# A change to a kernel

A Trainium2 kernel in Tile for eight cores. Each change is traced through the code before it is run; then its result is given, and at the end why.

## The inputs

From the reference program:

~~~python
kernel_name = 'mk_adaln_d1_jaxref_r4_11f3d8'
~~~

The reference program's inputs, by name, type and shape, before any split over the cores:

~~~text
L0_attn_hidden_states: bfloat16 [4, 1024, 512]
L0_attn_q_w: bfloat16 [512, 512]
L0_attn_q_b: bfloat16 [512]
L0_attn_k_w: bfloat16 [32, 512]
L0_attn_k_b: bfloat16 [32]
L0_attn_v_w: bfloat16 [32, 512]
L0_attn_v_b: bfloat16 [32]
L0_attn_o_w: bfloat16 [512, 512]
L0_attn_o_b: bfloat16 [512]
L0_ffn_SU_ug: bfloat16 [512]
L0_ffn_SU_dp: bfloat16 [2048]
L0_ffn_Wscale_ug: bfloat16 [4096]
L0_ffn_Wscale_dp: bfloat16 [512]
L0_ffn_W_up: bfloat16 [2048, 512]
L0_ffn_W_gate: bfloat16 [2048, 512]
L0_ffn_W_down: bfloat16 [512, 2048]
L0_c: bfloat16 [4, 512]
L0_wmod: bfloat16 [512, 3072]
~~~

## The kernel

This version passes the check below. Parts that the changes do not touch are left out, as marked.

~~~python
import math
from contextlib import ExitStack
from itertools import chain
import ml_dtypes
import numpy as np
import concourse.bass as bass
from concourse import mybir
from concourse.libnrt import ArmIdentity
from concourse.replica_groups import get_dma_mask_from_physical
BF = mybir.dt.bfloat16
F32 = mybir.dt.float32
AF = mybir.ActivationFunctionType
OP = mybir.AluOpType
AX = mybir.AxisListType
def input_shard_spec():
    ab = ("core_a", "core_b")
    abh = ("core_a", "core_b", "hbm")
    return {
        "L0_attn_hidden_states": (ab, None, None),
        "L0_wmod": (None, abh),
        "L0_ffn_W_up": (abh, None),
        "L0_ffn_W_gate": (abh, None),
        "L0_ffn_W_down": (abh, None),
    }
def _had(n):
    h = np.array([[1.0]])
    while h.shape[0] < n:
        h = np.block([[h, h], [h, -h]])
    return h
def _consts():
    ident = np.eye(128)
# ... lines 32 to 47 left out
def _flags():
    f = np.zeros((2, 128, 4))
    for p in range(2):
        for s in range(4):
            f[p, :, s] = 1.0 if (s % 2 == 1) == (p == 0) else 0.0
    return f.astype(ml_dtypes.bfloat16)
PLACE = {ArmIdentity(k, n=128).logical: ArmIdentity(k, n=128).pa for k in range(128)}
def _route(arm, rank):
    to = PLACE[arm.logical - arm.logical % 8 + rank]
    return to, get_dma_mask_from_physical(arm.pa.phys, to.phys)
def _arrivals(arm):
    first = arm.logical - arm.logical % 8
    return sum(bin(get_dma_mask_from_physical(PLACE[first + r].phys, PLACE[first].phys)).count("1") for r in range(1, 8))
RC_MIN, RC_MAX = 1e-30, 1e20
OWN = ([0, 3, 4, 7], [1, 2, 5, 6])
def kernel(tc, ins, outs):
    nc = tc.nc
    x_in = ins["L0_attn_hidden_states"]
    out = outs[0]
    pid = nc.partition_id()
    par = pid % 2
# ... lines 69 to 77 left out
    ):
        slow = []
        def mm(name, dtype=F32, shape=None):
            if slow:
                return PS.tile(shape or [128, 512], dtype, name=name, tag="ps")
            return PM.tile(shape or [128, 512], dtype, name=name, tag="mm")
        cst = P.tile([128, 640], BF, name="cst")
        ident = cst[:, 0:128]
# ... lines 86 to 89 left out
        crow = P.tile([4, 512], BF, name="crow")
        wm = P.tile([128, 4, 384], BF, name="wm")
        xo = P.tile([128, 4, 512], BF, name="xo")
        xt = P.tile([128, 4, 512], BF, name="xt", tag="txt")
        kvw = P.tile([64, 512], BF, name="kvw")
        qw = P.tile([128, 4, 512], BF, name="qw", tag="t4")
        NR = 65
        rows = P.tile([NR, 128], BF, name="rows")
        vbr = P.tile([1, 32], BF, name="vbr")
        flg = P.tile([128, 4], BF, name="flg")
        raw = P.tile([128, 3, 8, 128], BF, name="raw", tag="t6")
        ow = P.tile([128, 4, 512], BF, name="ow")
        modx = P.tile([128, 8, 8], F32, name="modx")
        wug = [P.tile([128, 8, 2, 4, 128], BF, name=f"wug{h}") for h in range(2)]
        wdn = P.tile([128, 8, 16, 64], BF, name="wdn")
        gat = [P.tile([128, 8, 512], BF, name=f"gat{s}") for s in range(3)]
        gat3 = [P.tile([128, 8, 256], BF, name=f"gat3{c}") for c in range(2)]
        cc = stack.enter_context(tc.collective(
            replica_groups=[list(range(8))],
            shared_outs=[modx[:], wug[0][:], wug[1][:], wdn[:]] + [g[:] for g in gat + gat3], sems=8))
        stack.enter_context(tc.manual_schedule(engines={
            mybir.EngineType.PE, mybir.EngineType.Activation, mybir.EngineType.DVE,
            mybir.EngineType.Pool, mybir.EngineType.SP}))
        ones = P.tile([128, 128], BF, name="ones")
        nc.vector.memset(ones[:], 1.0)
        warm = P.tile([128, 8], F32, name="warm")
        nc.scalar.activation(warm[:], ones[:, 0:8], AF.Tanh)
        mine_mod = P.tile([128, 8, 8], F32, name="mine_mod")
        nc.vector.memset(mine_mod[:], 0.0)
        vx = P.tile([128, 8, 33], BF, name="vx")
        vm = P.tile([128, 4, 33], BF, name="vm")
        nc.vector.memset(vx[:, :, 32:33], 1.0)
        mhalf = P.tile([128, 4], F32, name="mhalf")
        nc.vector.memset(mhalf[:], -0.5)
        own_t = [par, 3 - par, par + 4, 7 - par]
        oth_t = [1 - par, par + 2, 5 - par, par + 6]
        nc.sync.dma_start(out=crow[:], in_=ins["L0_c"][:, :])
        nc.sync.dma_start(out=cst[:], in_=cst_d[:, :])
        for s in range(4):
# ... lines 129 to 133 left out
        def raw_src(n):
            return ins[n][:, :].flatten().rearrange("(g q p) -> q g p", q=128, p=128)
# ... lines 136 to 142 left out
        nc.gpsimd.dma_start(out=rows[64:65, :].rearrange("o (g n) -> o g n", g=4),
                            in_=kb_row.unsqueeze(1).to_broadcast([1, 4, 32]))
        nc.sync.dma_start(out=vbr[:], in_=ins["L0_attn_v_b"].rearrange("(o n) -> o n", o=1))
        for s in range(4):
            nc.sync.dma_start(out=xt[:, s, :], in_=x_in[0, bass.ds(oth_t[s] * 128, 128), :])
# ... lines 148 to 153 left out
        class LN:
            def __init__(self, n):
                self.n = n
                self.mv = W.tile([128, 4, 2], F32, name="mv", bufs=3)
                self.rs = W.tile([128, 4], F32, name="rs", bufs=3)
                self.nm = W.tile([128, 4], F32, name="nm", bufs=3)
            def stat(self, i, src):
                st = W.tile([128, 6], F32, name="st", bufs=4)
                nc.vector.bn_stats(st[:], src)
                nc.vector.bn_aggr(self.mv[:, i, :], st[:])
            def root(self, a, b):
                ve = W.tile([128, 4], F32, name="ve", bufs=3)
                nc.vector.tensor_scalar(ve[:, a:b], self.mv[:, a:b, 1], 1e-5, 0.0, OP.add, OP.add)
                nc.gpsimd.tensor_tensor(out=self.rs[:, a:b], in0=ve[:, a:b], in1=mhalf[:, a:b], op=OP.pow)
            def neg(self, a, b):
                nc.vector.scalar_tensor_tensor(self.nm[:, a:b], self.mv[:, a:b, 0], -1.0, self.rs[:, a:b],
                                               OP.mult, OP.mult)
            def act(self, i, dst, src):
                nc.scalar.activation(dst, src, AF.Identity, bias=self.nm[:, i:i + 1], scale=self.rs[:, i:i + 1])
            def pool(self, i, dst, src):
                nc.gpsimd.tensor_scalar(dst, src, self.mv[:, i, 0:1], self.rs[:, i:i + 1], OP.subtract, OP.mult)
            def dve(self, i, dst, src):
                nc.vector.tensor_scalar(dst, src, self.mv[:, i, 0:1], self.rs[:, i:i + 1], OP.subtract, OP.mult)
        def heat(n):
            dum = mm("dum")
            for _ in range(n):
                nc.tensor.matmul(dum[:], ones[:], cst[:, 0:512], start=True, stop=True)
        mine_dn = P.tile([128, 16, 64], BF, name="mine_dn")
        mine_ug = [P.tile([128, 2, 4, 128], BF, name=f"mine_ug{h}") for h in range(2)]
        def prep_ug(h):
            s1s = []
            for i in range(2):
                p1 = mm("p1", shape=[128, 4, 128])
                for g in range(4):
                    nc.tensor.matmul(p1[:, g, :], raw[:, i, 4 * h + g, :], a4, start=True, stop=True)
                s1 = W.tile([128, 4, 4, 32], BF, name="s1")
                s1v, p1v = s1[:].rearrange("p c g i -> p g c i"), p1[:].rearrange("p g (c i) -> p g c i", c=4)
                if i == 0:
                    nc.scalar.copy(s1v, p1v)
                else:
                    nc.vector.tensor_copy(out=s1v, in_=p1v)
                s1s.append(s1)
                yield
            for i in range(2):
                p2 = mm("p2", shape=[128, 4, 128])
                nc.tensor.matmul(p2[:], h128, s1s[i][:], start=True, stop=True)
                nc.vector.tensor_tensor(out=mine_ug[h][:, i, :, :], in0=p2[:],
                                        in1=sus[:, 0:4].unsqueeze(2).to_broadcast([128, 4, 128]), op=OP.mult)
                if i == 0:
                    yield
            inc = cc.remote_dma_broadcast_einops(
                wug[h][:].rearrange("p r a c n -> p r (a c n)"), mine_ug[h][:].rearrange("p a c n -> p (a c n)"),
                remote_sem=cc.sems[1 + h], repeat="R p f -> S p R f")
            cc.wait_inc(cc.sems[1 + h], inc, acquire=[wug[h][:]])
            yield
        def prep_dn():
            s1s = []
            for g4 in range(2):
                p1 = mm("p1", shape=[128, 4, 128])
                for g in range(4):
                    nc.tensor.matmul(p1[:, g, :], raw[:, 2, 4 * g4 + g, :], a16, start=True, stop=True)
                s1 = W.tile([128, 4, 128], BF, name="s1")
                nc.vector.tensor_copy(out=s1[:], in_=p1[:])
                s1s.append(s1)
                yield
            for g4 in range(2):
                p3 = mm("p3", shape=[128, 4, 16, 8])
                nc.tensor.matmul(p3[:], h128, s1s[g4][:], start=True, stop=True)
                nc.vector.tensor_tensor(
                    out=mine_dn[:].rearrange("p c (g d) -> p g c d", d=8)[:, 4 * g4:4 * g4 + 4, :, :],
                    in0=p3[:],
                    in1=sus[:, 4:20].unsqueeze(1).unsqueeze(3).to_broadcast([128, 4, 16, 8]), op=OP.mult)
                if g4 == 0:
                    yield
            inc = cc.remote_dma_broadcast_einops(
                wdn[:].rearrange("p r c n -> p r (c n)"), mine_dn[:].rearrange("p c n -> p (c n)"),
                remote_sem=cc.sems[3], repeat="R p f -> S p R f")
            cc.wait_inc(cc.sems[3], inc, acquire=[wdn[:]])
            yield
        qT = P.tile([128, 4, 512], BF, name="qT")
        kT = P.tile([128, 1024], BF, name="kT")
        kTz = P.tile([128, 4, 1024], BF, name="kTz")
        nc.vector.memset(kTz[:], 0.0)
        def xn_t(half, ss, pts=None):
            pts = pts or [PS.tile([128, 2, 512], BF, name="pth", tag="ps") if half == 0 else mm("pth", BF, [128, 2, 512])
                          for _ in range(2)]
            for s in ss:
                for c in range(4):
                    nc.tensor.transpose(pts[c // 2][:, c % 2, 128 * s:128 * s + 128],
                                        xn[:, 4 * half + s, 128 * c:128 * c + 128], ident)
            return pts
        def h_evac(half, pts, act, c0=0, c1=512):
            for ch in range(4):
                dst, src = hT[:, ch, 512 * half + c0:512 * half + c1], pts[ch // 2][:, ch % 2, c0:c1]
                if (ch < 2) == act:
                    if act:
                        nc.scalar.activation(dst, src, AF.Identity, bias=modc[:, SA + ch:SA + ch + 1],
                                             scale=modc[:, CA + ch:CA + ch + 1])
                    else:
                        nc.vector.tensor_scalar(dst, src, modc[:, CA + ch:CA + ch + 1],
                                                modc[:, SA + ch:SA + ch + 1], OP.mult, OP.add)
        def k_proj(c0, c1):
            cs = slice(c0, c1)
            pkk = PA.tile([128, c1 - c0], F32, name="pkk", tag="pa")
            for k in range(4):
                nc.tensor.matmul(pkk[:], kwT[:, k, :, :], hT[:, k, cs], start=(k == 0), stop=(k == 3))
            nc.vector.tensor_scalar(kT[:, cs], pkk[:], cols[:, KB:KB + 1], 0.0, OP.add, OP.add)
            yield
            for g in range(4):
                nc.vector.tensor_copy(out=kTz[32 * g:32 * g + 32, g, cs], in_=kT[32 * g:32 * g + 32, cs])
            yield
        def v_proj(half):
            pv = PA.tile([128, 4, 32], F32, name="pv", tag="pa")
            for s in range(4):
                for k in range(4):
                    t0 = 512 * half + 128 * s
                    nc.tensor.matmul(pv[:, s, :], hT[:, k, t0:t0 + 128], vwT[:, k, :], start=(k == 0), stop=(k == 3))
            nc.vector.tensor_tensor(out=vx[:, 4 * half:4 * half + 4, 0:32], in0=pv[:],
                                    in1=vbb[:].unsqueeze(1).to_broadcast([128, 4, 32]), op=OP.add)
        def q_proj(c0):
            for f in range(4):
                pq = mm("pq", shape=[128, 256])
                for k in range(4):
                    nc.tensor.matmul(pq[:], qwT[:, k, 128 * f:128 * f + 128], hT[:, k, c0:c0 + 256],
                                     start=(k == 0), stop=(k == 3))
                if f % 2 or c0:
                    nc.vector.tensor_scalar(qT[:, f, c0:c0 + 256], pq[:], cols[:, f:f + 1], 0.0, OP.add, OP.add)
                else:
                    nc.scalar.activation(qT[:, f, c0:c0 + 256], pq[:], AF.Identity, bias=cols[:, f:f + 1], scale=1.0)
                if f % 2:
                    yield
        gob = P.tile([128, 512], BF, name="gob")
        gb = P.tile([128, 512], F32, name="gb")
        woT = P.tile([128, 4, 512], BF, name="woT", tag="t4")
        xr = P.tile([128, 4, 512], BF, name="xr")
        def row_bcast(e, dst):
            dgs = []
            for o in range(4):
                dg = W.tile([128, 128], BF, name="dg", bufs=4)
                nc.gpsimd.tensor_scalar(dg[:], ident, brow[:, e, o:o + 1], 0.0, OP.mult, OP.add)
                dgs.append(dg)
            yield
            pb = mm("pb")
            for o in range(4):
                nc.tensor.matmul(pb[:, 128 * o:128 * o + 128], ones[:], dgs[o][:], start=True, stop=True)
            nc.vector.tensor_copy(out=dst[:], in_=pb[:])
            yield
        def xr_steps():
            for s in range(4):
                nc.gpsimd.tensor_tensor(out=xr[:, s, :], in0=xo[:, s, :], in1=gob[:], op=OP.add)
                yield
        def wo_steps():
            for o in range(4):
                nc.gpsimd.tensor_scalar(ow[:, o, :], ow[:, o, :], gates[:, 0, o:o + 1], 0.0, OP.mult, OP.add)
            yield
            for k in range(4):
                pt = mm("pto", BF, [128, 1024])
                for o in range(4):
                    nc.tensor.transpose(pt[:, 128 * o:128 * o + 128], ow[:, o, 128 * k:128 * k + 128], ident)
                nc.vector.tensor_copy(out=woT[:, k, :], in_=pt[:, 0:512])
                yield
        gates = P.tile([128, 2, 4], F32, name="gates")
        sgh = P.tile([128, 16], F32, name="sgh")
        wprod = P.tile([128, 16], F32, name="wprod")
        brow = P.tile([128, 2, 4], F32, name="brow")
        modc = P.tile([128, 24], F32, name="modc")
        SA, CA, GA, SB, CB, GB = (4 * v for v in range(6))
        QB, SUG, SDP, OB, WSD, WSU, WSG, KB = 0, 4, 8, 24, 28, 32, 48, 64
# ... lines 322 to 324 left out
        cth = P.tile([128, 4, 4], F32, name="cth")
        nc.scalar.activation(cth[:], pcT[:], AF.Tanh, scale=0.5)
        csT = P.tile([128, 4, 4, 2], BF, name="csT")
# ... lines 328 to 330 left out
        xn = P.tile([128, 8, 512], BF, name="xn", tag="t8a")
        hT = P.tile([128, 4, 1024], BF, name="hT", tag="t8b")
        lo, lt = LN(4), LN(4)
        lo.stat(0, xo[:, 0, :])
        lo.stat(1, xo[:, 1, :])
        lo.root(0, 2)
# ... lines 337 to 345 left out
        inc = cc.remote_dma_broadcast_einops(modx[:], mine_mod[:], remote_sem=cc.sems[0],
                                             rearrange="R p S f -> S p R f")
        cc.wait_inc(cc.sems[0], inc, acquire=[modx[:]])
        lo.dve(0, xn[:, 0, :], xo[:, 0, :])
        lo.dve(1, xn[:, 1, :], xo[:, 1, :])
        lo.dve(2, xn[:, 2, :], xo[:, 2, :])
        lo.dve(3, xn[:, 3, :], xo[:, 3, :])
        qwT = P.tile([128, 4, 512], BF, name="qwT")
        kwT = P.tile([128, 4, 4, 32], BF, name="kwT")
        vwT = P.tile([128, 4, 32], BF, name="vwT")
        def qw_t(k, act):
            pt = mm("ptq", BF, [128, 1024])
            for o in range(4):
                nc.tensor.transpose(pt[:, 128 * o:128 * o + 128], qw[:, o, 128 * k:128 * k + 128], ident)
            if act:
                nc.scalar.copy(qwT[:, k, :], pt[:, 0:512])
            else:
                nc.vector.tensor_copy(out=qwT[:, k, :], in_=pt[:, 0:512])
# ... lines 364 to 366 left out
        cols = P.tile([128, NR], F32, name="cols")
        pvb = PA.tile([128, 32], F32, name="pvb", tag="pa")
        nc.tensor.matmul(pvb[:], ones[0:1, :], vbr[:], start=True, stop=True)
        vbb = P.tile([128, 32], F32, name="vbb")
        nc.vector.tensor_copy(out=cols[:], in_=prow[:, 0:NR])
        nc.vector.tensor_copy(out=vbb[:], in_=pvb[:])
        qw_t(0, True)
        pts = xn_t(0, range(0, 2))
        qw_t(1, True)
        pk = mm("pk", BF, [128, 1024])
        for k in range(4):
            nc.tensor.transpose(pk[:, 64 * k:64 * k + 64], kvw[:, 128 * k:128 * k + 128], ident[0:64, 0:64])
        pkv = pk[:, 0:256].rearrange("p (k t f) -> p k t f", k=4, t=2)
        nc.scalar.copy(kwT[:], pkv[:, :, 0, :].unsqueeze(2).to_broadcast([128, 4, 4, 32]))
        nc.scalar.copy(vwT[:], pkv[:, :, 1, :])
        xn_t(0, range(2, 4), pts)
        lt.stat(0, xt[:, 0, :])
        nc.vector.tensor_copy(out=modc[:].rearrange("p (r j) -> p r j", j=3), in_=modx[:, :, 0:3])
        for v in (CA, CB):
            nc.vector.tensor_scalar(modc[:, v:v + 4], modc[:, v:v + 4], 1.0, 0.0, OP.add, OP.add)
        h_evac(0, pts, True, 0, 256)
        h_evac(0, pts, False, 0, 256)
        qw_t(2, False)
        qw_t(3, False)
        h_evac(0, pts, True, 256, 512)
        h_evac(0, pts, False, 256, 512)
        sus = P.tile([128, 20], F32, name="sus")
        nc.vector.tensor_scalar(sus[:, 0:4], cols[:, SUG:SUG + 4], 1.0 / math.sqrt(512.0), 0.0, OP.mult, OP.add)
        nc.vector.tensor_scalar(sus[:, 4:20], cols[:, SDP:SDP + 16], 1.0 / math.sqrt(2048.0), 0.0, OP.mult, OP.add)
        G = nc.gpsimd
        for e, v in enumerate((GA, GB)):
            sg = W.tile([128, 4], F32, name="sg4")
            G.tensor_scalar(sg[:], modc[:, v:v + 4], 0.0, 0.0, OP.is_ge, OP.add)
            mg = W.tile([128, 4], F32, name="mg4")
            G.tensor_scalar(mg[:], modc[:, v:v + 4], 0.25, 0.0, OP.max, OP.add)
            ml = W.tile([128, 4], F32, name="ml4")
# ... lines 403 to 408 left out
        ug0, ug1, pdn, wo = prep_ug(0), prep_ug(1), prep_dn(), wo_steps()
        ro, rb, xrs = row_bcast(0, gob), row_bcast(1, gb), xr_steps()
        for _ in k_proj(0, 256):
            pass
        for _ in q_proj(0):
            pass
        next(ro)
        for s in range(1, 4):
            lt.stat(s, xt[:, s, :])
            if s % 2:
                lt.root(s - 1, s + 1)
        for s in range(4):
            lt.dve(s, xn[:, 4 + s, :], xt[:, s, :])
        def kv_other():
            v_proj(0)
            yield
            pts = xn_t(1, range(4))
            yield
            h_evac(1, pts, True)
            h_evac(1, pts, False)
            yield
            kp = k_proj(512, 1024)
            next(kp)
            yield
            next(kp)
            yield
        def kv_rest():
            v_proj(1)
            yield
            nc.gpsimd.tensor_tensor(out=vm[:], in0=vx[:, 4:8, :],
                                    in1=flg[:].unsqueeze(2).to_broadcast([128, 4, 33]), op=OP.mult)
            nc.vector.tensor_scalar(sgh[:], cols[:, WSG:WSG + 16], 0.5, 0.0, OP.mult, OP.add)
            nc.vector.tensor_tensor(out=wprod[:], in0=sgh[:], in1=cols[:, WSU:WSU + 16], op=OP.mult)
            yield
        scale = 1.0 / math.sqrt(32.0)
        t8a = P.tile([128, 2, 4, 512], BF, name="t8a", tag="t8a")
        attn = t8a[:, 0, :, :]
        xn2 = t8a[:, 1, :, :]
        x1 = P.tile([128, 4, 512], BF, name="x1", tag="t8b")
        units = []
        for s in range(4):
            for gp in range(2):
                blocks = [("o", s), ("t", s)] + [(w, j) for j in range(s) for w in ("o", "t")]
                for b, (kind, j) in enumerate(blocks):
                    units.append((s, gp, kind, j, b == 0, b == len(blocks) - 1))
        EARLY = 6
        order = [0, 2, 4, 6, 8, 10, 1, 3, 5, 7, 9, 11] + list(range(12, len(units)))
        pTe = P.tile([128, EARLY, 8, 128], BF, name="pTe", tag="t16")
        avo = [0, 1, 2, 3, 4, 6, 5, 7, 8, 10, 9, 11] + list(range(12, len(units)))
        for i, un in enumerate(units):
            if un[4] and i >= 12:
                avo[i], avo[i + 1] = i + 1, i
        avpos = {u: (units[i][4], units[i][5]) for i, u in enumerate(avo)}
        avs = {7: [0], 8: [1], 9: [2, 3], 10: [4, 6, 5], 11: [7], 12: [8, 10, 9], 13: [11]}
        for i in range(12, len(units)):
            avs.setdefault(i + 2, []).append(avo[i])
        qTs_of = []
        def q_swap():
            qTs_of.append(P.tile([128, 4, 256], BF, name="qTs", tag="txt"))
            for a in (0, 64):
                nc.gpsimd.tensor_copy(out=qTs_of[0][a:a + 64, :, :], in_=qT[64 - a:128 - a, :, 256:512])
                yield
        ps_of, pt_of, pa_of = {}, {}, {}
        rcs = P.tile([128, 8, 8, 1], F32, name="rcs")
        def qk(i):
            s, gp, kind, j, first, last = units[i]
            ps = PS.tile([128, 2, 4, 128], F32, name="ps", tag="ps")
            kc = 128 * j + (512 if kind == "t" else 0)
            for u in range(2):
                g = 2 * gp + u
                if s or kind == "o":
                    nc.tensor.matmul(ps[:, u, :, :], kTz[:, g, kc:kc + 128], qT[:, :, 128 * s:128 * s + 128],
                                     start=True, stop=True)
                else:
                    r = 32 * g
                    nc.tensor.matmul(ps[:, u, :, :], kT[r:r + 32, kc:kc + 128],
                                     qT[r:r + 32, :, 128 * s:128 * s + 128], start=True, stop=True)
            ps_of[i] = ps
        def qk4(a):
            for i in (a, a + 1):
                ps_of[i] = PS.tile([128, 2, 4, 128], F32, name="ps", tag="ps")
            for i in (a, a + 1):
                s, gp, kind, j, first, last = units[i]
                kc = 128 * j + (512 if kind == "t" else 0)
                for u in range(2):
                    if i == a:
                        r, q = 64 * gp + 32 * u, qT[:, :, 128 * s:128 * s + 128]
                    else:
                        r, q = 64 * (1 - gp) + 32 * u, qTs_of[0][:, :, 128 * (s - 2):128 * (s - 2) + 128]
                    nc.tensor.matmul(ps_of[i][:, u, :, :], kT[r:r + 32, kc:kc + 128], q[r:r + 32],
                                     start=True, stop=True)
        def ex(i):
            s, gp, kind, j, first, last = units[i]
            if order.index(i) < EARLY:
                pT = pTe[:, order.index(i), :, :]
            else:
                pT = W.tile([128, 8, 128], BF, name="pT", bufs=5)
            nc.scalar.activation(pT[:], ps_of.pop(i)[:].rearrange("p u f q -> p (u f) q"), AF.Exp, scale=scale)
            if kind == "o" and j == s:
                nc.gpsimd.affine_select(out=pT[:], in_=pT[:], pattern=[[0, 8], [1, 128]], compare_op=OP.is_ge,
                                        fill=0.0, base=0, channel_multiplier=-1)
            pt_of[i] = pT
        def av(i):
            s, gp, kind, j, first, last = units[i]
            first, last = avpos[i]
            if first:
                pa_of[0] = PA.tile([128, 8, 33], F32, name="pa", tag="pa")
            pa, pT = pa_of[0], pt_of.pop(i)
            v = vx[:, j, :] if kind == "o" else (vm[:, j, :] if j == s else vx[:, 4 + j, :])
            for e in range(8):
                nc.tensor.matmul(pa[:, e, :], pT[:, e, :], v, start=(first and e == 0), stop=(last and e == 7),
                                 skip_group_check=True)
            if last:
                rc = rcs[:, 2 * s + gp, :, :]
                nc.vector.reciprocal(rc, pa[:, :, 32:33])
                for u in range(2):
                    nc.vector.tensor_tensor(
                        out=attn[:, s, :].rearrange("p (f g d) -> p g f d", g=4, d=32)[:, 2 * gp + u],
                        in0=pa[:, 4 * u:4 * u + 4, 0:32],
                        in1=rc[:, 4 * u:4 * u + 4, :].to_broadcast([128, 4, 32]), op=OP.mult)
        good = P.tile([1, 1], mybir.dt.int32, name="good")
        def range_check():
            ge = P.tile([128, 64], F32, name="ge")
# ... lines 532 to 534 left out
            cnt = P.tile([128, 1], F32, name="cnt")
            nc.vector.tensor_reduce(out=cnt[:], in_=ge[:], axis=AX.X, op=OP.add)
            cntb = P.tile([128, 1], BF, name="cntb")
# ... lines 538 to 543 left out
        def slow_attention():
            cau = P.tile([128, 128], F32, name="cau")
# ... lines 546 to 548 left out
            flb = P.tile([128, 4], F32, name="flb")
            nc.vector.tensor_scalar(flb[:], flg[:], -1.0, 1e30, OP.add, OP.mult)
            for s in range(4):
                n = 128 * (s + 1)
                for h in range(16):
                    f, r = h // 4, 32 * (h % 4)
                    sc = P.tile([128, 2, 512], F32, name="sc", tag="t6")
                    for t in range(2):
                        px = mm("px")
                        nc.tensor.matmul(px[:, 0:n], qT[r:r + 32, f, 128 * s:128 * s + 128],
                                         kT[r:r + 32, 512 * t:512 * t + n], start=True, stop=True)
# ... lines 560 to 566 left out
                    mx = W.tile([128, 1], F32, name="mx")
                    nc.vector.tensor_reduce(out=mx[:], in_=sc[:, :, 0:n], axis=AX.XY, op=OP.max)
                    nc.vector.tensor_scalar(mx[:], mx[:], -scale, 0.0, OP.mult, OP.add)
                    pq = W.tile([128, 2, 512], BF, name="pq2", bufs=1)
# ... lines 571 to 575 left out
                    pT = W.tile([128, 8, 128], BF, name="pT", bufs=5)
# ... lines 577 to 579 left out
                    for j in range(s + 1):
                        for t in range(2):
                            nc.tensor.matmul(pa[:, 0:33], pT[:, 4 * t + j, :], vx[:, 4 * t + j, :],
                                             start=(j == 0 and t == 0), stop=(j == s and t == 1))
                    rx = W.tile([128, 1], F32, name="rx")
                    nc.vector.reciprocal(rx[:], pa[:, 32:33])
                    nc.vector.tensor_scalar(attn[:, s, 32 * h:32 * h + 32], pa[:, 0:32], rx[:], 0.0, OP.mult, OP.add)
        h2Ta = P.tile([128, 2, 4, 256], BF, name="h2Ta")
        def o_steps(s):
            pt = mm("pta", BF, [128, 1024])
            for k in range(4):
                nc.tensor.transpose(pt[:, 128 * k:128 * k + 128], attn[:, s, 128 * k:128 * k + 128], ident)
            aT = W.tile([128, 4, 128], BF, name="aT")
            nc.vector.tensor_copy(out=aT[:].rearrange("p k q -> p (k q)"), in_=pt[:, 0:512])
            yield
            po = mm("po")
            for k in range(4):
                nc.tensor.matmul(po[:], aT[:, k, :], woT[:, k, :], start=(k == 0), stop=(k == 3))
            nc.vector.tensor_tensor(out=x1[:, s, :], in0=po[:], in1=xr[:, s, :], op=OP.add)
            l = LN(1)
            l.stat(0, x1[:, s, :])
            l.root(0, 1)
            yield
            l.dve(0, xn2[:, s, :], x1[:, s, :])
            yield
            pt = mm("pt2", BF, [128, 4, 128])
            for k in range(4):
                nc.tensor.transpose(pt[:, k, :], xn2[:, s, 128 * k:128 * k + 128], ident)
            yield
            for k in range(4):
                nc.vector.tensor_scalar(h2Ta[:, s // 2, k, 128 * (s % 2):128 * (s % 2) + 128], pt[:, k, :],
                                        modc[:, CB + k:CB + k + 1], modc[:, SB + k:SB + k + 1], OP.mult, OP.add)
            yield
        gTa_of = []
        def gta(half, m, c0, c1):
            if not gTa_of:
                gTa_of.append(P.tile([128, 2, 16, 256], BF, name="gTa", tag="t16"))
            return gTa_of[0][:, half, m, c0:c1]
        def up_steps(half, c0=0, c1=256):
            n = c1 - c0
            for mi in range(16):
                r, hf = mi % 8, mi // 8
                m = 2 * r + hf
                if half and mi % 5 < 2:
                    pf = PS.tile([128, 2, n], F32, name="pfs", tag="ps")
                else:
                    pf = mm("pf", shape=[128, 2, n])
                for a in (1, 0):
                    for k in range(4):
                        nc.tensor.matmul(pf[:, a, :], wug[hf][:, r, a, k, :], h2Ta[:, half, k, c0:c1],
                                         start=(k == 0), stop=(k == 3))
                th = W.tile([128, n], F32, name="th", bufs=3)
                nc.scalar.activation(th[:], pf[:, 1, :], AF.Tanh, scale=sgh[:, m:m + 1])
                z = W.tile([128, n], BF, name="z", bufs=3)
                nc.vector.scalar_tensor_tensor(z[:], th[:], 1.0, pf[:, 1, :], OP.add, OP.mult)
                nc.vector.scalar_tensor_tensor(gta(half, m, c0, c1), pf[:, 0, :], wprod[:, m:m + 1], z[:],
                                               OP.mult, OP.mult)
                yield
        pd_of = {}
        def down(s):
            if not slow:
                pd_of[s] = mm("pd")
            for c in range(16):
                nc.tensor.matmul(pd_of[s][:], gta(s // 2, c, 128 * (s % 2), 128 * (s % 2) + 128), wdn[:, :, c, :],
                                 start=(c == 0), stop=(c == 15))
        def final(s):
            fin = gat[s][:, 0, :]
            nc.vector.tensor_tensor(out=fin, in0=pd_of[s][:], in1=gb[:], op=OP.mult)
            nc.vector.tensor_tensor(out=fin, in0=fin, in1=x1[:, s, :], op=OP.add)
        def store(dst, s, a, b):
            for p in range(2):
                t = OWN[p][s]
                nc.sync.dma_start(
                    out=out[:, 128 * t:128 * t + 128, a:b].rearrange("b p d -> p b d"),
                    in_=dst[:].rearrange("q (b t) d -> q t b d", t=2)[:, p, :, :])
        def gather(sem, parts):
            for arm in tc.SwitchCoreId([mybir.EngineType.Pool, mybir.EngineType.SP], n=128):
                rank = arm.logical % 8
                if rank:
                    to, mask = _route(arm, 0)
                    for dst, *_ in parts:
                        cc.remote_dma(dst[:, rank, :], dst[:, 0, :], remote_sem=cc.sems[sem], pid=to.pnc,
                                      routing_id=to.rid, dma_engine_mask=mask)
                else:
                    cc.wait_inc(cc.sems[sem], len(parts) * _arrivals(arm), acquire=[p[0][:, 1:8, :] for p in parts])
                    for part in parts:
                        store(*part)
# ... lines 667 to 669 left out
        ko, kv, qs, q2 = kv_other(), kv_rest(), q_swap(), q_proj(256)
        kb = k_proj(256, 512)
        plan = {
            1: [ko], 2: [ko], 3: [ko], 4: [ko, q2], 5: [ko, kv, kv, q2, kb], 6: [kb, wo, ug0], 7: [ug0, qs], 8: [ro, qs],
            9: [ug0, xrs], 10: [ug0, wo, xrs], 11: [wo, wo, o[0], xrs], 12: [wo, ug1, xrs], 13: [o[0]],
            14: [o[1], ug1], 15: [o[1]], 16: [o[0], ug1], 17: [o[0], o[0], o[1], ug1],
            19: [o[1], o[1]], 22: [pdn], 23: [pdn], 24: [pdn], 25: [pdn], 27: [rb], 30: [rb],
# ... lines 677 to 682 left out
        PAIR = 18
        def fill(rate):
            fill.acc += rate
            while fill.acc >= 1:
                next(ups, None)
                fill.acc -= 1
        fill.acc = 0.0
# ... lines 690 to 698 left out
        qk4(PAIR)
# ... lines 700 to 715 left out
        for _ in ups:
# ... lines 717 to 720 left out
        E = mybir.EngineType
# ... lines 722 to 744 left out
        for _ in up_steps(1, 0, 128):
# ... lines 746 to 749 left out
        for _ in up_steps(1, 128, 256):
            pass
        for h in range(2):
            pd = PS.tile([128, 256], F32, name="pdh", tag="ps")
# ... lines 754 to 761 left out
~~~

## The check

Each version is built for the chip and then run in the instruction-level simulator with its race detector on. The run must end, and the outputs must be finite and agree with the reference within bounds. A version can fail by a data race, a semaphore race, a deadlock, NaN or inf, wrong values, a read of memory that it has not written, or a refusal by the build. The simulator fills memory that was never written with NaN and refuses most reads of bytes that still belong to an earlier tile. Tile gives a tile its slot at its first write; tiles of one tag take their slots in the order in which the code first writes them, while other ready work may be reordered; a deadlock over slots is found when the kernel is built.

## Change 1, to the kernel above

~~~diff
--- before.py
+++ after.py
@@ -90,7 +90,6 @@
         crow = P.tile([4, 512], BF, name="crow")
         wm = P.tile([128, 4, 384], BF, name="wm")
         xo = P.tile([128, 4, 512], BF, name="xo")
-        xt = P.tile([128, 4, 512], BF, name="xt", tag="txt")
         kvw = P.tile([64, 512], BF, name="kvw")
         qw = P.tile([128, 4, 512], BF, name="qw", tag="t4")
         NR = 65
@@ -104,9 +103,13 @@
         wdn = P.tile([128, 8, 16, 64], BF, name="wdn")
         gat = [P.tile([128, 8, 512], BF, name=f"gat{s}") for s in range(3)]
         gat3 = [P.tile([128, 8, 256], BF, name=f"gat3{c}") for c in range(2)]
+        kTt = [P.tile([128, 512], BF, name=f"kT{t}") for t in range(2)]
+        kTzt = [P.tile([128, 4, 512], BF, name=f"kTz{t}") for t in range(2)]
+        vxt = [P.tile([128, 4, 33], BF, name=f"vx{t}") for t in range(2)]
         cc = stack.enter_context(tc.collective(
             replica_groups=[list(range(8))],
-            shared_outs=[modx[:], wug[0][:], wug[1][:], wdn[:]] + [g[:] for g in gat + gat3], sems=8))
+            shared_outs=[modx[:], wug[0][:], wug[1][:], wdn[:], kTt[1][:], kTzt[1][:], vxt[1][:]]
+            + [g[:] for g in gat + gat3], sems=10))
         stack.enter_context(tc.manual_schedule(engines={
             mybir.EngineType.PE, mybir.EngineType.Activation, mybir.EngineType.DVE,
             mybir.EngineType.Pool, mybir.EngineType.SP}))
@@ -116,13 +119,11 @@
         nc.scalar.activation(warm[:], ones[:, 0:8], AF.Tanh)
         mine_mod = P.tile([128, 8, 8], F32, name="mine_mod")
         nc.vector.memset(mine_mod[:], 0.0)
-        vx = P.tile([128, 8, 33], BF, name="vx")
         vm = P.tile([128, 4, 33], BF, name="vm")
-        nc.vector.memset(vx[:, :, 32:33], 1.0)
+        nc.vector.memset(vxt[0][:, :, 32:33], 1.0)
         mhalf = P.tile([128, 4], F32, name="mhalf")
         nc.vector.memset(mhalf[:], -0.5)
         own_t = [par, 3 - par, par + 4, 7 - par]
-        oth_t = [1 - par, par + 2, 5 - par, par + 6]
         nc.sync.dma_start(out=crow[:], in_=ins["L0_c"][:, :])
         nc.sync.dma_start(out=cst[:], in_=cst_d[:, :])
         for s in range(4):
@@ -143,8 +144,6 @@
         nc.gpsimd.dma_start(out=rows[64:65, :].rearrange("o (g n) -> o g n", g=4),
                             in_=kb_row.unsqueeze(1).to_broadcast([1, 4, 32]))
         nc.sync.dma_start(out=vbr[:], in_=ins["L0_attn_v_b"].rearrange("(o n) -> o n", o=1))
-        for s in range(4):
-            nc.sync.dma_start(out=xt[:, s, :], in_=x_in[0, bass.ds(oth_t[s] * 128, 128), :])
         for h in range(2):
             for i, n in enumerate(("L0_ffn_W_up", "L0_ffn_W_gate")):
                 nc.sync.dma_start(out=raw[:, i, 4 * h:4 * h + 4, :], in_=raw_src(n)[:, 4 * h:4 * h + 4, :])
@@ -231,20 +230,18 @@
             cc.wait_inc(cc.sems[3], inc, acquire=[wdn[:]])
             yield
         qT = P.tile([128, 4, 512], BF, name="qT")
-        kT = P.tile([128, 1024], BF, name="kT")
-        kTz = P.tile([128, 4, 1024], BF, name="kTz")
-        nc.vector.memset(kTz[:], 0.0)
-        def xn_t(half, ss, pts=None):
-            pts = pts or [PS.tile([128, 2, 512], BF, name="pth", tag="ps") if half == 0 else mm("pth", BF, [128, 2, 512])
-                          for _ in range(2)]
+        nc.vector.memset(kTzt[1][:], 0.0)
+        nc.vector.memset(kTzt[0][:], 0.0)
+        def xn_t(ss, pts=None):
+            pts = pts or [PS.tile([128, 2, 512], BF, name="pth", tag="ps") for _ in range(2)]
             for s in ss:
                 for c in range(4):
                     nc.tensor.transpose(pts[c // 2][:, c % 2, 128 * s:128 * s + 128],
-                                        xn[:, 4 * half + s, 128 * c:128 * c + 128], ident)
+                                        xn[:, s, 128 * c:128 * c + 128], ident)
             return pts
-        def h_evac(half, pts, act, c0=0, c1=512):
+        def h_evac(pts, act, c0, c1):
             for ch in range(4):
-                dst, src = hT[:, ch, 512 * half + c0:512 * half + c1], pts[ch // 2][:, ch % 2, c0:c1]
+                dst, src = hT[:, ch, c0:c1], pts[ch // 2][:, ch % 2, c0:c1]
                 if (ch < 2) == act:
                     if act:
                         nc.scalar.activation(dst, src, AF.Identity, bias=modc[:, SA + ch:SA + ch + 1],
@@ -252,24 +249,36 @@
                     else:
                         nc.vector.tensor_scalar(dst, src, modc[:, CA + ch:CA + ch + 1],
                                                 modc[:, SA + ch:SA + ch + 1], OP.mult, OP.add)
-        def k_proj(c0, c1):
-            cs = slice(c0, c1)
-            pkk = PA.tile([128, c1 - c0], F32, name="pkk", tag="pa")
-            for k in range(4):
-                nc.tensor.matmul(pkk[:], kwT[:, k, :, :], hT[:, k, cs], start=(k == 0), stop=(k == 3))
-            nc.vector.tensor_scalar(kT[:, cs], pkk[:], cols[:, KB:KB + 1], 0.0, OP.add, OP.add)
-            yield
-            for g in range(4):
-                nc.vector.tensor_copy(out=kTz[32 * g:32 * g + 32, g, cs], in_=kT[32 * g:32 * g + 32, cs])
-            yield
-        def v_proj(half):
-            pv = PA.tile([128, 4, 32], F32, name="pv", tag="pa")
+        def k_proj():
+            pkk = PA.tile([128, 512], F32, name="pkk", tag="pa")
+            for c0 in (0, 256):
+                cs = slice(c0, c0 + 256)
+                for k in range(4):
+                    nc.tensor.matmul(pkk[:, cs], kwT[:, k, :, :], hT[:, k, cs], start=(k == 0), stop=(k == 3))
+                if c0:
+                    nc.scalar.activation(kTt[0][:, cs], pkk[:, cs], AF.Identity, bias=cols[:, KB:KB + 1], scale=1.0)
+                else:
+                    nc.vector.tensor_scalar(kTt[0][:, cs], pkk[:, cs], cols[:, KB:KB + 1], 0.0, OP.add, OP.add)
+        def to_sibling(sem, pairs):
+            for arm in tc.SwitchCoreId([mybir.EngineType.Pool], n=128):
+                to, mask = _route(arm, arm.logical % 8 ^ 1)
+                for d, a in pairs:
+                    cc.remote_dma(d, a, remote_sem=cc.sems[sem], pid=to.pnc, routing_id=to.rid, dma_engine_mask=mask)
+                inc = len(pairs) * bin(mask).count("1")
+            return inc
+        def v_proj():
+            pv = mm("pv", shape=[128, 4, 32])
             for s in range(4):
                 for k in range(4):
-                    t0 = 512 * half + 128 * s
-                    nc.tensor.matmul(pv[:, s, :], hT[:, k, t0:t0 + 128], vwT[:, k, :], start=(k == 0), stop=(k == 3))
-            nc.vector.tensor_tensor(out=vx[:, 4 * half:4 * half + 4, 0:32], in0=pv[:],
+                    nc.tensor.matmul(pv[:, s, :], hT[:, k, 128 * s:128 * s + 128], vwT[:, k, :],
+                                     start=(k == 0), stop=(k == 3))
+            nc.vector.tensor_tensor(out=vxt[0][:, :, 0:32], in0=pv[:],
                                     in1=vbb[:].unsqueeze(1).to_broadcast([128, 4, 32]), op=OP.add)
+        def kz():
+            for g in range(4):
+                nc.vector.tensor_copy(out=kTzt[0][32 * g:32 * g + 32, g, :], in_=kTt[0][32 * g:32 * g + 32, :])
+                if g % 2:
+                    yield
         def q_proj(c0):
             for f in range(4):
                 pq = mm("pq", shape=[128, 256])
@@ -328,9 +337,9 @@
         nc.vector.scalar_tensor_tensor(csT[:], cth[:].unsqueeze(3).to_broadcast([128, 4, 4, 2]), 1.0,
                                        pcT[:].unsqueeze(3).to_broadcast([128, 4, 4, 2]), OP.add, OP.mult)
         heat(8)
-        xn = P.tile([128, 8, 512], BF, name="xn", tag="t8a")
-        hT = P.tile([128, 4, 1024], BF, name="hT", tag="t8b")
-        lo, lt = LN(4), LN(4)
+        xn = P.tile([128, 4, 512], BF, name="xn", tag="t8a")
+        hT = P.tile([128, 4, 512], BF, name="hT", tag="t8b")
+        lo = LN(4)
         lo.stat(0, xo[:, 0, :])
         lo.stat(1, xo[:, 1, :])
         lo.root(0, 2)
@@ -371,7 +380,7 @@
         nc.vector.tensor_copy(out=cols[:], in_=prow[:, 0:NR])
         nc.vector.tensor_copy(out=vbb[:], in_=pvb[:])
         qw_t(0, True)
-        pts = xn_t(0, range(0, 2))
+        pts = xn_t(range(0, 2))
         qw_t(1, True)
         pk = mm("pk", BF, [128, 1024])
         for k in range(4):
@@ -379,17 +388,16 @@
         pkv = pk[:, 0:256].rearrange("p (k t f) -> p k t f", k=4, t=2)
         nc.scalar.copy(kwT[:], pkv[:, :, 0, :].unsqueeze(2).to_broadcast([128, 4, 4, 32]))
         nc.scalar.copy(vwT[:], pkv[:, :, 1, :])
-        xn_t(0, range(2, 4), pts)
-        lt.stat(0, xt[:, 0, :])
+        xn_t(range(2, 4), pts)
         nc.vector.tensor_copy(out=modc[:].rearrange("p (r j) -> p r j", j=3), in_=modx[:, :, 0:3])
         for v in (CA, CB):
             nc.vector.tensor_scalar(modc[:, v:v + 4], modc[:, v:v + 4], 1.0, 0.0, OP.add, OP.add)
-        h_evac(0, pts, True, 0, 256)
-        h_evac(0, pts, False, 0, 256)
+        for c in (0, 256):
+            h_evac(pts, True, c, c + 256)
+            h_evac(pts, False, c, c + 256)
         qw_t(2, False)
         qw_t(3, False)
-        h_evac(0, pts, True, 256, 512)
-        h_evac(0, pts, False, 256, 512)
+        k_proj()
         sus = P.tile([128, 20], F32, name="sus")
         nc.vector.tensor_scalar(sus[:, 0:4], cols[:, SUG:SUG + 4], 1.0 / math.sqrt(512.0), 0.0, OP.mult, OP.add)
         nc.vector.tensor_scalar(sus[:, 4:20], cols[:, SDP:SDP + 16], 1.0 / math.sqrt(2048.0), 0.0, OP.mult, OP.add)
@@ -408,37 +416,19 @@
         G.tensor_tensor(out=brow[:, 1, :], in0=gates[:, 1, :], in1=cols[:, WSD:WSD + 4], op=OP.mult)
         ug0, ug1, pdn, wo = prep_ug(0), prep_ug(1), prep_dn(), wo_steps()
         ro, rb, xrs = row_bcast(0, gob), row_bcast(1, gb), xr_steps()
-        for _ in k_proj(0, 256):
-            pass
+        inc = to_sibling(8, [(kTt[1][:], kTt[0][:])] + [
+            (kTzt[1][32 * g:32 * g + 32, g, :], kTt[0][32 * g:32 * g + 32, :]) for g in range(4)])
+        cc.wait_inc(cc.sems[8], inc, acquire=[kTt[1][:], kTzt[1][:]])
         for _ in q_proj(0):
             pass
-        next(ro)
-        for s in range(1, 4):
-            lt.stat(s, xt[:, s, :])
-            if s % 2:
-                lt.root(s - 1, s + 1)
-        for s in range(4):
-            lt.dve(s, xn[:, 4 + s, :], xt[:, s, :])
-        def kv_other():
-            v_proj(0)
-            yield
-            pts = xn_t(1, range(4))
-            yield
-            h_evac(1, pts, True)
-            h_evac(1, pts, False)
-            yield
-            kp = k_proj(512, 1024)
-            next(kp)
-            yield
-            next(kp)
-            yield
-        def kv_rest():
-            v_proj(1)
-            yield
-            nc.gpsimd.tensor_tensor(out=vm[:], in0=vx[:, 4:8, :],
+        v_proj()
+        cc.wait_inc(cc.sems[9], to_sibling(9, [(vxt[1][:], vxt[0][:])]), acquire=[vxt[1][:]])
+        nc.vector.tensor_scalar(sgh[:], cols[:, WSG:WSG + 16], 0.5, 0.0, OP.mult, OP.add)
+        nc.vector.tensor_tensor(out=wprod[:], in0=sgh[:], in1=cols[:, WSU:WSU + 16], op=OP.mult)
+        kzs = kz()
+        def vms():
+            nc.gpsimd.tensor_tensor(out=vm[:], in0=vxt[1][:],
                                     in1=flg[:].unsqueeze(2).to_broadcast([128, 4, 33]), op=OP.mult)
-            nc.vector.tensor_scalar(sgh[:], cols[:, WSG:WSG + 16], 0.5, 0.0, OP.mult, OP.add)
-            nc.vector.tensor_tensor(out=wprod[:], in0=sgh[:], in1=cols[:, WSU:WSU + 16], op=OP.mult)
             yield
         scale = 1.0 / math.sqrt(32.0)
         t8a = P.tile([128, 2, 4, 512], BF, name="t8a", tag="t8a")
@@ -451,20 +441,19 @@
                 blocks = [("o", s), ("t", s)] + [(w, j) for j in range(s) for w in ("o", "t")]
                 for b, (kind, j) in enumerate(blocks):
                     units.append((s, gp, kind, j, b == 0, b == len(blocks) - 1))
-        EARLY = 6
-        order = [0, 2, 4, 6, 8, 10, 1, 3, 5, 7, 9, 11] + list(range(12, len(units)))
-        pTe = P.tile([128, EARLY, 8, 128], BF, name="pTe", tag="t16")
-        avo = [0, 1, 2, 3, 4, 6, 5, 7, 8, 10, 9, 11] + list(range(12, len(units)))
+        order = [0, 2, 1, 3] + list(range(4, len(units)))
+        avo = list(range(len(units)))
         for i, un in enumerate(units):
-            if un[4] and i >= 12:
+            if un[4] and i >= 4:
                 avo[i], avo[i + 1] = i + 1, i
         avpos = {u: (units[i][4], units[i][5]) for i, u in enumerate(avo)}
-        avs = {7: [0], 8: [1], 9: [2, 3], 10: [4, 6, 5], 11: [7], 12: [8, 10, 9], 13: [11]}
-        for i in range(12, len(units)):
+        avs = {4: [0], 5: [1, 2]}
+        avs[6] = [3]
+        for i in range(4, len(units)):
             avs.setdefault(i + 2, []).append(avo[i])
         qTs_of = []
         def q_swap():
-            qTs_of.append(P.tile([128, 4, 256], BF, name="qTs", tag="txt"))
+            qTs_of.append(P.tile([128, 4, 256], BF, name="qTs"))
             for a in (0, 64):
                 nc.gpsimd.tensor_copy(out=qTs_of[0][a:a + 64, :, :], in_=qT[64 - a:128 - a, :, 256:512])
                 yield
@@ -473,15 +462,15 @@
         def qk(i):
             s, gp, kind, j, first, last = units[i]
             ps = PS.tile([128, 2, 4, 128], F32, name="ps", tag="ps")
-            kc = 128 * j + (512 if kind == "t" else 0)
+            t, kc = int(kind == "t"), 128 * j
             for u in range(2):
                 g = 2 * gp + u
-                if s or kind == "o":
-                    nc.tensor.matmul(ps[:, u, :, :], kTz[:, g, kc:kc + 128], qT[:, :, 128 * s:128 * s + 128],
+                if s:
+                    nc.tensor.matmul(ps[:, u, :, :], kTzt[t][:, g, kc:kc + 128], qT[:, :, 128 * s:128 * s + 128],
                                      start=True, stop=True)
                 else:
                     r = 32 * g
-                    nc.tensor.matmul(ps[:, u, :, :], kT[r:r + 32, kc:kc + 128],
+                    nc.tensor.matmul(ps[:, u, :, :], kTt[t][r:r + 32, kc:kc + 128],
                                      qT[r:r + 32, :, 128 * s:128 * s + 128], start=True, stop=True)
             ps_of[i] = ps
         def qk4(a):
@@ -489,20 +478,17 @@
                 ps_of[i] = PS.tile([128, 2, 4, 128], F32, name="ps", tag="ps")
             for i in (a, a + 1):
                 s, gp, kind, j, first, last = units[i]
-                kc = 128 * j + (512 if kind == "t" else 0)
+                t, kc = int(kind == "t"), 128 * j
                 for u in range(2):
                     if i == a:
                         r, q = 64 * gp + 32 * u, qT[:, :, 128 * s:128 * s + 128]
                     else:
                         r, q = 64 * (1 - gp) + 32 * u, qTs_of[0][:, :, 128 * (s - 2):128 * (s - 2) + 128]
-                    nc.tensor.matmul(ps_of[i][:, u, :, :], kT[r:r + 32, kc:kc + 128], q[r:r + 32],
+                    nc.tensor.matmul(ps_of[i][:, u, :, :], kTt[t][r:r + 32, kc:kc + 128], q[r:r + 32],
                                      start=True, stop=True)
         def ex(i):
             s, gp, kind, j, first, last = units[i]
-            if order.index(i) < EARLY:
-                pT = pTe[:, order.index(i), :, :]
-            else:
-                pT = W.tile([128, 8, 128], BF, name="pT", bufs=5)
+            pT = W.tile([128, 8, 128], BF, name="pT", bufs=5)
             nc.scalar.activation(pT[:], ps_of.pop(i)[:].rearrange("p u f q -> p (u f) q"), AF.Exp, scale=scale)
             if kind == "o" and j == s:
                 nc.gpsimd.affine_select(out=pT[:], in_=pT[:], pattern=[[0, 8], [1, 128]], compare_op=OP.is_ge,
@@ -514,7 +500,7 @@
             if first:
                 pa_of[0] = PA.tile([128, 8, 33], F32, name="pa", tag="pa")
             pa, pT = pa_of[0], pt_of.pop(i)
-            v = vx[:, j, :] if kind == "o" else (vm[:, j, :] if j == s else vx[:, 4 + j, :])
+            v = vxt[0][:, j, :] if kind == "o" else (vm[:, j, :] if j == s else vxt[1][:, j, :])
             for e in range(8):
                 nc.tensor.matmul(pa[:, e, :], pT[:, e, :], v, start=(first and e == 0), stop=(last and e == 7),
                                  skip_group_check=True)
@@ -556,7 +542,7 @@
                     for t in range(2):
                         px = mm("px")
                         nc.tensor.matmul(px[:, 0:n], qT[r:r + 32, f, 128 * s:128 * s + 128],
-                                         kT[r:r + 32, 512 * t:512 * t + n], start=True, stop=True)
+                                         kTt[t][r:r + 32, 0:n], start=True, stop=True)
                         if s:
                             nc.vector.tensor_copy(out=sc[:, t, 0:n - 128], in_=px[:, 0:n - 128])
                         if t == 0:
@@ -579,7 +565,7 @@
                     pa = mm("pax")
                     for j in range(s + 1):
                         for t in range(2):
-                            nc.tensor.matmul(pa[:, 0:33], pT[:, 4 * t + j, :], vx[:, 4 * t + j, :],
+                            nc.tensor.matmul(pa[:, 0:33], pT[:, 4 * t + j, :], vxt[t][:, j, :],
                                              start=(j == 0 and t == 0), stop=(j == s and t == 1))
                     rx = W.tile([128, 1], F32, name="rx")
                     nc.vector.reciprocal(rx[:], pa[:, 32:33])
@@ -613,7 +599,7 @@
         gTa_of = []
         def gta(half, m, c0, c1):
             if not gTa_of:
-                gTa_of.append(P.tile([128, 2, 16, 256], BF, name="gTa", tag="t16"))
+                gTa_of.append(P.tile([128, 2, 16, 256], BF, name="gTa"))
             return gTa_of[0][:, half, m, c0:c1]
         def up_steps(half, c0=0, c1=256):
             n = c1 - c0
@@ -667,20 +653,19 @@
         osteps = [o_steps(s) for s in range(4)]
         ups = chain(up_steps(0, 0, 128), up_steps(0, 128, 256))
         o = osteps
-        ko, kv, qs, q2 = kv_other(), kv_rest(), q_swap(), q_proj(256)
-        kb = k_proj(256, 512)
+        vmg, qs, q2 = vms(), q_swap(), q_proj(256)
         plan = {
-            1: [ko], 2: [ko], 3: [ko], 4: [ko, q2], 5: [ko, kv, kv, q2, kb], 6: [kb, wo, ug0], 7: [ug0, qs], 8: [ro, qs],
-            9: [ug0, xrs], 10: [ug0, wo, xrs], 11: [wo, wo, o[0], xrs], 12: [wo, ug1, xrs], 13: [o[0]],
-            14: [o[1], ug1], 15: [o[1]], 16: [o[0], ug1], 17: [o[0], o[0], o[1], ug1],
-            19: [o[1], o[1]], 22: [pdn], 23: [pdn], 24: [pdn], 25: [pdn], 27: [rb], 30: [rb],
+            0: [ug0, kzs], 1: [ug0, kzs, ro], 2: [ug0, vmg], 3: [ug0, ro, wo], 4: [wo, xrs], 5: [wo, q2], 6: [wo, q2, xrs],
+            7: [o[0], qs], 8: [ug1, qs], 9: [o[0], ug1], 10: [xrs], 11: [o[0], ug1], 12: [o[0], xrs],
+            13: [o[0], ug1], 14: [], 15: [o[1]], 16: [pdn], 17: [o[1]],
+            19: [o[1], pdn], 20: [o[1]], 21: [o[1], pdn], 23: [pdn], 24: [rb], 25: [rb],
             26: [o[2]], 28: [o[2]], 31: [o[2]], 33: [o[2], o[2]],
         }
         n = len(units)
         qk(order[0])
         qk(order[1])
         ex(order[0])
-        PAIR = 18
+        PAIR, FILL = 18, 14
         def fill(rate):
             fill.acc += rate
             while fill.acc >= 1:
@@ -696,6 +681,8 @@
                 av(e)
             for g in plan.get(i, []):
                 next(g, None)
+            if i >= FILL:
+                fill(1)
         qk4(PAIR)
         for i in range(PAIR, n, 2):
             ex(i)
~~~

### Trace

1. Hunks in order.
 - `xt` (tag `txt`) and its four loads go, with `oth_t`. `kTt`, `kTzt`, `vxt` become pairs; index 1 joins `shared_outs`, and `sems` goes from 8 to 10.
 - The ones memset covers `vxt[0]` only. Both `kTzt` are zeroed on Vector.
 - `xn_t`, `h_evac`, `k_proj` and `v_proj` handle one half. `pkk` is [128,512]; `pv` moves from tag `pa` to `mm`. `to_sibling` and `kz` are new.
 - `xn` and `hT` halve and `lt` goes. `k_proj()` runs before `sus`.
 - `kv_other` and `kv_rest` are replaced by sends on sems 8 and 9, plus `vms`.
 - `order`, `avo` and `avs` change. `pTe` goes, and all `pT` use the 5-slot tag. `qTs` and `gTa` lose their shared tags.
 - `qk` takes row tiles for all of s=0. `slow_attention` is reindexed.
 - `plan` is rewritten, and `fill(1)` runs from i=14.

2. `k_proj` in one bank: does the second `start` harm the first half? 512 fp32 is 2 KiB, one bank. The first group has stopped before the second clears its bits, and the Trainium skill's PSUM page says clearing touches bits, not data. The Vector read of `pkk[:, 0:256]` shares the bank with the next matmuls, but they are one tile, whose two-engine accesses to a bank Tile serialises. The Activation read comes after its own matmuls. Closed.

3. Can a sibling's write reach `kTzt[1]` before the local `nc.vector.memset(kTzt[1][:], 0.0)`? That memset precedes the Vector write of `csT` in program order. `mine_mod` comes later, in lines partly left out, and is broadcast on sem 0. The sibling reads `modx` into `modc` after its wait, then forms `hT`, then `kTt[0]`, then sends. Provided the unseen modulation goes through `csT`, the arrival follows the memset. `wait_inc(..., acquire=[kTt[1][:], kTzt[1][:]])` covers local readers. No fault is shown.

4. Who writes the whole of `vxt[0]` before it is sent? Columns 0:32 come from `v_proj`, column 32 from the memset. The send copies all 33, so `vxt[1]` has its ones. `kTt[0]` is written 0:256 by Vector and 256:512 by Activation before its five copies. Closed by `v_proj()` standing ahead of `to_sibling(9, ...)`.

5. Semaphore counts. Sem 8 expects five copies times the mask's bit count, sem 9 one copy. `inc` is left from the last arm of the switch, so every arm must have the same bit count towards its sibling. The mask function is not printed; open, but each sem carries one sender and one wait.

6. `qk` for s=0: `ps[:, u, :, :]` is 512 fp32, so u=0 and u=1 are different banks. Row tiles 32g therefore never share a bank within the unit. Closed.

7. `pT` with 5 slots. The head of the loop is left out. The old `order[6]` (unit 1) needs the `kT` written by the fourth `ko` at plan 4, which puts `qk(order[i+1])` and `ex(order[i])` at trip i. On that reading i=4 has five `pT` live (units 0, 2, 1, 3, 4), then `av(0)` frees one. At i=5 unit 5 takes it, and `avs[5]` = [1, 2] frees two. At i=6 unit 6 has a slot. No overrun on that reading. Whether trip 0 runs `plan[0]` is not printed.

8. `av` order: `avo` = 0, 1, 2, 3, 5, 4, 6, 7, 9, 8, ... `avs[6]` becomes [3, 5]. `avpos` gives start to 0, 2, 5 and stop to 1, 3, 7. `vm` is written at plan 2, before `av(1)` at i=5. Closed.

9. Generators have no printed drain before their use, so each needs its full number of `next` calls from `plan`.
 - `prep_ug` needs 4: `ug0` has 0, 1, 2, 3; `ug1` has 8, 9, 11, 13.
 - `kzs` needs 2: has 0, 1. `ro` needs 2: has 1, 3. `xrs` needs 4: has 4, 6, 10, 12.
 - `q2` needs 2: has 5, 6. `qs` needs 2: has 7, 8. `pdn` needs 4: has 16, 19, 21, 23.
 - `o[0]` needs 5: has 7, 9, 11, 12, 13. `o[1]` needs 5: has 15, 17, 19, 20, 21.
 - `wo_steps` yields once after the `ow` scaling, then once per k in 0..3, so it needs 5. The new plan has it at 3, 4, 5 and 6: four. The old plan had 6, 10, 11 twice and 12: five.

10. Following the missing `wo`: next 1 scales `ow`; next 2 writes `woT[:, 0, :]`, next 3 `woT[:, 1, :]`, next 4 `woT[:, 2, :]`. Nothing in the plan writes `woT[:, 3, :]`. The second `next(o[0])` at i=9 runs `nc.tensor.matmul(po[:], aT[:, k, :], woT[:, k, :], ...)` for k=0..3, including k=3.

11. Could another line supply it? `woT` is written only in `wo_steps`. The left-out lines 690 to 695 head the same loop, unchanged, and served a plan with exactly five calls; a drain after the loop would come too late for i=9. `woT` has tag `t4`, shared with `qw`, which the query loads filled. So the bytes under `woT[:, 3, :]` are either those of the earlier tile `qw` or, with another slot, never written. The read is illegal on any schedule.

12. Remaining places. `x1` (tag `t8b`) is first written at i=9, after `hT`'s last reader, `q2`, at i=6. `fill(1)` at i=14 needs `h2Ta` columns 0:128, finished by `o[0]` at 13, and `wug[0]`, sent by plan 3. Later fill rates are left out. `gob` (plan 3) precedes `xrs` (plan 4). No fault here.

13. Weighing: the sibling exchange, the risky-looking part, holds as far as it is printed. Mask bit counts and trip 0 stay open, but neither repairs step 10. The short count of `wo` is certain, and it is met at the first output projection, before any wrong value could reach an output. The forecast is a refused read of `woT[:, 3, :]`, unwritten bytes still belonging to `qw`.

Verdict before the run: it reads memory that it has not written, or goes out of bounds (chance of passing: 4 in 100).

### Result

The version read memory that it had not written, or went out of bounds.

~~~text
concourse.bass_interp.WorkerFailure: Worker process crashed during simulation: 1 (exit code 1), 2 (exit code 1), 3 (exit code 1), 4 (exit code 1), 5 (exit code 1), 6 (exit code 1), 7 (exit code 1), 8 (exit code 1)
Worker 1 raised RuntimeError: Attempt to read data for sbuf tensor woT_190 (id: 43) accessed memory that's potentially conflicting with
- qw_121 (line 94, id: 11)
(The other workers' errors are in this exception's `raised`, and on stderr.)
~~~

## Trying a fix

Steps 9 to 11 found it: `woT_190` (id 43) over `qw_121` (line 94, id 11) is the unwritten `woT[:, 3, :]`. Trip 7 can supply the fifth `wo` before `po`. Trip 0 is likely run; spare `kzs` and `ug0` calls cover the same slip if it is not.

~~~diff
--- before.py
+++ after.py
@@ -656,6 +656,6 @@
         vmg, qs, q2 = vms(), q_swap(), q_proj(256)
         plan = {
-            0: [ug0, kzs], 1: [ug0, kzs, ro], 2: [ug0, vmg], 3: [ug0, ro, wo], 4: [wo, xrs], 5: [wo, q2], 6: [wo, q2, xrs],
-            7: [o[0], qs], 8: [ug1, qs], 9: [o[0], ug1], 10: [xrs], 11: [o[0], ug1], 12: [o[0], xrs],
+            0: [ug0, kzs], 1: [ug0, kzs, ro], 2: [ug0, vmg, kzs], 3: [ug0, ro, wo], 4: [wo, xrs, ug0], 5: [wo, q2], 6: [wo, q2, xrs],
+            7: [wo, o[0], qs], 8: [ug1, qs], 9: [o[0], ug1], 10: [xrs], 11: [o[0], ug1], 12: [o[0], xrs],
             13: [o[0], ug1], 14: [], 15: [o[1]], 16: [pdn], 17: [o[1]],
             19: [o[1], pdn], 20: [o[1]], 21: [o[1], pdn], 23: [pdn], 24: [rb], 25: [rb],
~~~

Five `wo` calls now write all four slices before `po` is formed at trip 9. The spare calls emit nothing when the generators are already exhausted, because `next(g, None)` accepts that. The new `pto` takes an `mm` slot just before `pta`, and its copy frees it. No space is added. The later fill rates, the mask counts and any race in the sibling exchange, which the crash could have hidden, remain the main risks. Chance of passing: 83 in 100.

The patched version passed the check.

The run confirms that the fifth `wo` at 7 cures the refused read; the patched version was not run on a chip. By the count of calls, trips 4, 5, 6 or 8 should do too. The spare `kzs` at 2 and `ug0` at 4 guess at the left-out loop head: no run tested them alone, and they do nothing if trip 0 runs. Nothing of the change is given up.

## Why change 1 failed

The deciding rule is the generator's count in the code: `wo_steps` needs five `next` calls, and the last must come before the second `next(o[0])`. Before the change `wo` stood at 6, 10, twice at 11 and at 12, ahead of that call at 13. The refusal of an earlier tile's bytes is the checker's. A chip would be harmed (not run): by the code, the projection multiplies by old query weights, giving wrong sums with no error.

The trace in hindsight. Steps 9 to 11 decided it, and they hold. The message settles step 11's open alternative: the slot was shared. Steps 3, 5, 7, 11 and 12 rest partly on code not printed: the modulation, the mask's bit count, the head of the loop, whether a drain exists, and the later fill rates. The failure excludes a drain that finishes `wo` in time. The patched version's pass bears out the sem 8 and 9 counts of step 5 in the simulator, and the `pT` slots of step 7 at the build. It leaves open whether trip 0 runs, because the spare calls would cover its absence; in that case change 1 was also one `kzs` and one `ug0` call short. The trace named no second fault, and the runs showed none.

To carry over. When a change rewrites a plan that advances generators, count each generator's yields against its entries, and check that the last needed call comes before the first reader of what it writes.
